# A change to a kernel

A Trainium2 kernel in Tile. Each change is traced through the code before it is run; then its result is given, and at the end why.

## The inputs

From the reference program:

~~~python
kernel_name = 'mk_xattn_ffn_d1_seqx_r4_f78b94'
~~~

The reference program's inputs, by name, type and shape:

~~~text
x: float32 [4, 512, 256]
ctx_1024: float32 [4, 1024, 256]
mask_BxS2_ik0: int32 [4, 1024]
L0_xattn_w_q: float32 [256, 256]
L0_xattn_w_k: float32 [256, 256]
L0_xattn_w_v: float32 [256, 256]
L0_xattn_w_o: float32 [256, 256]
L0_ffn_ln1_weight: float32 [256]
L0_ffn_ln1_bias: float32 [256]
L0_ffn_ln2_weight: float32 [256]
L0_ffn_ln2_bias: float32 [256]
L0_ffn_qkv_weight: float32 [384, 256]
L0_ffn_proj_weight: float32 [256, 256]
L0_ffn_router_weight: float32 [8, 256]
L0_ffn_moe_w1: float32 [8, 256, 512]
L0_ffn_moe_w2: float32 [8, 512, 256]
~~~

## The kernel

This version passes the check below. Parts that the changes do not touch are left out, as marked.

~~~python
from contextlib import ExitStack
import concourse.bass as bass
import concourse.tile as tile
from concourse import mybir
from concourse._compat import with_exitstack
F32 = mybir.dt.float32
I32 = mybir.dt.int32
AF = mybir.ActivationFunctionType
ALU = mybir.AluOpType
AX = mybir.AxisListType
PSUM = bass.MemoryType.PSUM
ENGINE = mybir.EngineType
P = 128
B, S, SK, D = 4, 512, 1024, 256
H, DK, KVH, REP = 16, 16, 4, 4
E, F = 8, 512
NQT = S // P
NKC = SK // P
NC = H // 4
KC = D // P
M = B * NC
EPS = 1e-5
SCALE = 0.25
MASKED = -40000.0
AHEAD = 10
FEW = 0.5
PAIRED = 8 * M - AHEAD
VRING = 12
KRING = 3
ROW = D + E + 1
TOKENS = B * S
FAR = 1.0e6
FIRST, SECOND, TILES, EARLY_ALL = 9, 17, 39, 14
SHARED = 2 * E * KC * F + FIRST * ROW + 2 * D + 2 * S + 3 * D
W1RING = 8
LISTS = (FIRST, SECOND - FIRST, TILES - SECOND)
ORDERED = {ENGINE.PE, ENGINE.Activation, ENGINE.DVE, ENGINE.Pool, ENGINE.SP}
C_ROPE = 0
C_FOLD = C_ROPE + SK
C_ID = C_FOLD + P
C_DEN = C_ID + P
C_SPREAD = C_DEN + NC * H
C_KROWS = C_SPREAD + NC * P
C_QROW = C_KROWS + P
C_MAXROW = C_QROW + P
C_RANK = C_MAXROW + P
C_END = C_RANK + E
class Plan:
    VECTOR = 2.0
    def __init__(self):
        self.pieces = []
    def add(
        self, cost, first, last, f, *args, behind=None, lag=1, also=None, vector=0, slack=0
    ):
        waits = [(n, l) for n, l in ((behind, lag), (also, 1)) if n is not None]
        self.pieces.append([cost, first, last, f, args, waits, None, vector, slack])
        return len(self.pieces) - 1
    def chain(self, first, last, pieces, behind=None, other=()):
        slack = last - first - sum(p[1] for p in pieces)
        at = first
# ... lines 61 to 104 left out
    def length(T, cost, vector):
        if T < 0:
            return 0.1 * (cost + vector)
        own, vectors = (3.3, 2.5) if T < PAIRED else (2.2, 0.0)
        tensor = max(own + cost, 4.0 + 0.2 * cost if T < PAIRED else 0.0)
        late = max(vectors + vector - tensor, 0.0)
        return tensor + 0.7 * late + 0.1 * cost**2 + 0.05 * vector**2
# ... lines 112 to 119 left out
        def change(T, sign, piece):
            c, v = sign * piece[0], sign * piece[7]
            return self.length(T, cost[T] + c, vector[T] + v) - self.length(T, cost[T], vector[T])
# ... lines 123 to 161 left out
):
    nc = tc.nc
    keep = ctx.enter_context(tc.tile_pool(name="keep", bufs=1))
    k2 = ctx.enter_context(tc.tile_pool(name="k2", bufs=2))
    k3 = ctx.enter_context(tc.tile_pool(name="k3", bufs=3))
    psw = ctx.enter_context(tc.tile_pool(name="psw", bufs=4, space=PSUM))
    pss = ctx.enter_context(tc.tile_pool(name="pss", bufs=3, space=PSUM))
    pso = ctx.enter_context(tc.tile_pool(name="pso", bufs=1, space=PSUM))
    ahead = [False]
    def bank(name, maxima=False):
        if ahead[0] and not maxima:
            return pss.tile([P, 512], F32, tag="s", name=name)
        return psw.tile([P, 512], F32, tag="w", name=name)
    ident = keep.tile([P, P], F32, name="ident")
    rank = keep.tile([P, E], F32, name="rank")
    xt = keep.tile([P, B, NQT, D], F32, name="xt")
    wo_sb = keep.tile([P, KC, D], F32, name="wo_sb")
    qkv_sb = keep.tile([P, KC, 384], F32, name="qkv_sb")
    proj_sb = keep.tile([P, KC, D], F32, name="proj_sb")
    router_sb = keep.tile([P, KC, E], F32, name="router_sb")
    ln_sb = keep.tile([P, 4, KC], F32, name="ln_sb")
    power = keep.tile([P, 1], F32, name="power")
    shared = keep.tile([P, SHARED], F32, name="shared")
    given = [0]
    def part(n, size):
        at = [given[0] + size * i for i in range(n)]
        given[0] += n * size
        return [shared[:, a : a + size] for a in at]
    WEIGHTS = E * KC * F
    SLOT = H * 2 * DK
# ... lines 192 to 211 left out
    def turn(ring):
        n = turns[id(ring)] = turns.get(id(ring), -1) + 1
        return ring[n % len(ring)]
    nc.gpsimd.memset(power, -0.5)
    def power_of(v, n, tag, name):
        r = k2.tile([P, n], F32, tag=f"r{tag}", name=f"r{name}")
        nc.gpsimd.tensor_tensor(r, v, power.to_broadcast([P, n]), ALU.pow)
        return r
    def newton(v, r, n, tag, name):
        s = k2.tile([P, n], F32, tag=f"s{tag}", name=f"s{name}")
        nc.vector.scalar_tensor_tensor(s, v, -0.5, r, ALU.mult, ALU.mult)
        nc.vector.tensor_tensor(s, s, r, ALU.mult)
        nc.vector.scalar_tensor_tensor(r, s, 1.5, r, ALU.add, ALU.mult)
    def statistics(src, n, tag, name):
        st = k2.tile([P, n, 6], F32, tag=f"st{tag}", name=f"st{name}")
        mv = k2.tile([P, n, 2], F32, tag=f"mv{tag}", name=f"mv{name}")
        for i in range(n):
            nc.vector.bn_stats(st[:, i, :], src(i))
            nc.vector.bn_aggr(mv[:, i, :], st[:, i, :])
        return mv
    def transposed(dst, src, name, weight=None):
        ps = bank(name)
        for c in range(KC):
            for i in range(2):
                n = 2 * c + i
                nc.tensor.transpose(
                    ps[:, n * P : (n + 1) * P], src(i)[:, c * P : (c + 1) * P], ident
                )
        if weight is None:
            nc.scalar.copy(dst.rearrange("p c m -> p (c m)"), ps)
        else:
            for c in range(KC):
                nc.scalar.activation(
                    dst[:, c, :],
                    ps[:, 2 * c * P : 2 * (c + 1) * P],
                    AF.Identity,
                    bias=ln_sb[:, weight + 1, c : c + 1],
                    scale=ln_sb[:, weight, c : c + 1],
                )
    def wide(name, tag="wide", bufs=2):
        return k2.tile([P, KC, 2 * P], F32, tag=tag, name=name, bufs=bufs)
    def numbers(name, pattern, base, per_partition=0):
        n = 1
        for _, count in pattern:
            n *= count
        i = k2.tile([P, 64], I32, tag="numbers", name=f"{name}_i", bufs=1)
        nc.gpsimd.iota(i[:, 0:n], pattern=pattern, base=base, channel_multiplier=per_partition)
        f = keep.tile([P, n], F32, name=name)
        nc.gpsimd.tensor_copy(f, i[:, 0:n])
        return f
# ... lines 262 to 264 left out
    gate = keep.tile([P, B, NQT, 2], F32, name="gate")
    named = {}
    def prepare():
        named["token"] = numbers("token", [[P, B * NQT]], TOKENS, 1)
        zeros = named["zeros"] = keep.tile([P, ROW], F32, name="zeros")
        nc.gpsimd.memset(zeros, 0.0)
        nc.gpsimd.memset(zeros[:, ROW - 1 : ROW], FAR)
        ones = named["ones"] = keep.tile([P, P], F32, name="ones")
        nc.gpsimd.memset(ones, 1.0)
        before = named["before"] = keep.tile([P, P], F32, name="before")
# ... lines 275 to 280 left out
        base = named["base"] = keep.tile([P, E], F32, name="base")
        nc.gpsimd.tensor_copy(base, base0)
        earlier = named["earlier"] = keep.tile([P, E, E], F32, name="earlier")
        nc.vector.tensor_tensor(
            earlier,
            rank.unsqueeze(1).to_broadcast([P, E, E]),
            rank.unsqueeze(2).to_broadcast([P, E, E]),
            ALU.is_gt,
        )
    def fill(e):
        filled.append(
            nc.sync.dma_start(
                out=table[e * TOKENS : (e + 1) * TOKENS, :].rearrange("(k p) w -> p k w", p=P),
                in_=named["zeros"].unsqueeze(1).to_broadcast([P, TOKENS // P, ROW]),
            )
        )
    def after(inst, others):
        for o in others:
            tc.add_manual_dep(
                inst.ins,
                o.ins.name,
                mybir.DependencyInfo(mybir.DependencyClass.Sync, mybir.DependencyReason.DATA),
                reason="rows of a table",
            )
    keys, values = {}, {}
    HALF = 2 * H
    def norms_of(b, h):
        n = f"n{b}_{h}"
        mv = statistics(lambda i: xt[:, b, 2 * h + i, :], 2, "n", n)
        v = k2.tile([P, 2, 2], F32, tag="vn", name=f"v{n}")
        nc.vector.tensor_scalar(v[:, 0, :], mv[:, :, 1], EPS, None, ALU.add)
        nc.vector.reciprocal(v[:, 1, :], v[:, 0, :])
        nc.vector.tensor_tensor(v[:, 1, :], v[:, 1, :], mv[:, :, 1], ALU.mult)
        nc.vector.tensor_scalar(v[:, 1, :], v[:, 1, :], EPS, None, ALU.add)
        flat = v.rearrange("p a t -> p (a t)")
        return mv, flat, power_of(flat, 4, "n", n)
    def norms_end(b, h, mv, flat, r):
        n = f"{b}_{h}"
        newton(flat, r, 4, "n", f"n{n}")
        both = k2.tile([P, 2], F32, tag="both", name=f"both{n}")
        back = k2.tile([P, 2], F32, tag="back", name=f"back{n}")
        minus = k2.tile([P, 2], F32, tag="minus2", name=f"minus2{n}")
        nc.vector.tensor_tensor(both, r[:, 0:2], r[:, 2:4], ALU.mult)
        nc.vector.tensor_tensor(back, flat[:, 2:4], r[:, 2:4], ALU.mult)
        nc.vector.scalar_tensor_tensor(minus, mv[:, :, 0], -1.0, both, ALU.mult, ALU.mult)
        return both, back, minus
    late = {}
    def products_of(name, b):
        if b < B - 1:
            return k2.tile([P, B - 1, HALF, DK], F32, tag="pr", name=name, bufs=1)
        return late["pool"].tile([P, B, HALF, DK], F32, tag="prlast", name=name, bufs=2)
    def half(b, h):
        n = f"{b}_{h}"
        last = b == B - 1
        mv, *rest = norms_of(b, h)
        yield "D1.7 G1.1"
        both, back, minus = norms_end(b, h, mv, *rest)
        t0 = 2 * h
        if last:
            yield "D1.1!"
        hn = k2.tile([P, 2, D], F32, tag="hn", name=f"hn{n}")
        for i in range(2):
            src = xt[:, b, t0 + i, :]
            of = slice(i, i + 1)
            if last:
                nc.scalar.activation(
                    hn[:, i, :], src, AF.Identity, bias=minus[:, of], scale=both[:, of]
                )
            else:
                nc.vector.tensor_scalar(
                    hn[:, i, :], src, mv[:, i, 0:1], both[:, of], ALU.subtract, ALU.mult
                )
        yield "A1.2!"
        hT = wide(f"hT{n}")
        transposed(hT, lambda i: hn[:, i, :], f"psh{n}", 0)
        yield "P0.5 A1.1!"
        if h == 0:
            keys[b] = keep.tile([P, NQT, KVH * DK], F32, tag=f"keys{b}", name=f"keys{b}")
            values[b] = keep.tile([P, NQT, KVH * DK], F32, tag=f"values{b}", name=f"values{b}")
        q = k2.tile([P, 2, D], F32, tag="q", name=f"q{n}", bufs=1)
        for i in range(2):
            ps = bank(f"psq{n}_{i}")
            for c in range(KC):
                nc.tensor.matmul(
                    ps[:, :384],
                    hT[:, c, i * P : (i + 1) * P],
                    qkv_sb[:, c, :],
                    start=(c == 0),
                    stop=(c == KC - 1),
                )
            nc.scalar.copy(q[:, i, :], ps[:, :D])
            copy = nc.scalar.copy if last else nc.vector.tensor_copy
            copy(keys[b][:, t0 + i, :], ps[:, D : D + KVH * DK])
            copy(values[b][:, t0 + i, :], ps[:, D + KVH * DK : 384])
            yield "P1.3 A0.9!"
        def of_batch(kv, j):
            return (
                kv[j][:, t0 : t0 + 2, :]
                .rearrange("p t (k d) -> p (t k) d", d=DK)
                .unsqueeze(2)
                .to_broadcast([P, 2 * KVH, REP, DK])
            )
        def grouped(x):
            return x.rearrange("p (k r) d -> p k r d", r=REP)
        if b == 0:
# ... lines 386 to 388 left out
            at = k2.tile([P, HALF, DK], F32, tag="at", name=f"at{n}", bufs=1)
            nc.gpsimd.tensor_copy(grouped(at), of_batch(values, 0))
            yield
        else:
            def engine(j):
                return nc.vector if last and j % 2 else nc.gpsimd
# ... lines 395 to 403 left out
            sc = k2.tile([P, B, HALF], F32, tag="sc", name=f"sc{n}")[:, 0 : b + 1, :]
            top = k2.tile([P, HALF], F32, tag="top", name=f"top{n}")
# ... lines 406 to 408 left out
            nc.vector.tensor_reduce(top, by_head, AX.X, ALU.max)
            nc.vector.tensor_tensor(sc, sc, top.unsqueeze(1).to_broadcast(over), ALU.subtract)
            if last:
                yield "D3!"
            nc.scalar.activation(sc, sc, AF.Exp, scale=SCALE)
            yield "A2.9"
            nc.vector.tensor_reduce(top, by_head, AX.X, ALU.add)
            nc.vector.reciprocal(top, top)
            nc.vector.tensor_tensor(sc, sc, top.unsqueeze(1).to_broadcast(over), ALU.mult)
            yield "D1"
            at = k2.tile([P, HALF, DK], F32, tag="at", name=f"at{n}", bufs=1)
            pr = products_of(f"pv{n}", b)
            for j in range(b + 1):
                engine(j).tensor_tensor(
# ... lines 423 to 425 left out
                    .rearrange("p (k r) -> p k r", r=REP)
                    .unsqueeze(3)
                    .to_broadcast([P, 2 * KVH, REP, DK]),
                    ALU.mult,
                )
# ... lines 431 to 438 left out
            for j in range(1, 1 if last else b + 1):
                (nc.vector if b == 2 else nc.gpsimd).tensor_tensor(at, at, pr[:, j], ALU.add)
            yield "D2.2!"
        aT = wide(f"aT{n}")
        rows_of = at.rearrange("p (i h) d -> p i (h d)", i=2)
        transposed(aT, lambda i: rows_of[:, i, :], f"psa{n}")
        yield "P0.5 A0.6!"
        h2 = k2.tile([P, 2, D], F32, tag="h2", name=f"h2{n}", bufs=1)
        for i in range(2):
            ps = bank(f"psp{n}_{i}")
            for c in range(KC):
                nc.tensor.matmul(
                    ps[:, 0:D],
                    aT[:, c, i * P : (i + 1) * P],
# ... lines 453 to 461 left out
        v = k2.tile([P, 2], F32, tag="vm", name=f"vm{n}")
# ... lines 463 to 467 left out
        rows = k2.tile([P, 2, ROW], F32, tag="rows", name=f"rows{n}")
# ... lines 469 to 476 left out
        ps = bank(f"psl{n}")
# ... lines 478 to 487 left out
        lg = k2.tile(small, F32, tag="lg", name=f"lg{n}")
        m = k2.tile([P, 2, 1], F32, tag="m", name=f"m{n}")
# ... lines 490 to 499 left out
        cand = k2.tile(small, F32, tag="cand", name=f"cand{n}")
        left = k2.tile(small, F32, tag="left", name=f"left{n}")
        ranks = rank.unsqueeze(1).to_broadcast(small)
        picks = k2.tile([P, 2, 2, E], F32, tag="picks", name=f"picks{n}")
        def largest(dst, src, k):
            g = gate[:, b, t0 : t0 + 2, k : k + 1]
            nc.vector.tensor_reduce(gate[:, b, t0 : t0 + 2, k], src, AX.X, ALU.max)
            nc.vector.tensor_tensor(cand, src, g.to_broadcast(small), ALU.is_equal)
            nc.vector.tensor_tensor(cand, cand, ranks, ALU.mult)
            nc.vector.tensor_reduce(m, cand, AX.X, ALU.max)
            nc.vector.tensor_tensor(dst, cand, m.to_broadcast(small), ALU.is_equal)
# ... lines 511 to 514 left out
        chosen = k2.tile(small, F32, tag="chosen", name=f"chosen{n}")
# ... lines 516 to 520 left out
        base, before, ones = named["base"], named["before"], named["ones"]
        ps = bank(f"psr{n}")
# ... lines 523 to 529 left out
        place = k2.tile(small, F32, tag="place", name=f"place{n}")
# ... lines 531 to 540 left out
        pos = k2.tile([P, 2, 2], F32, tag="pos", name=f"pos{n}")
        nc.vector.tensor_reduce(pos, picks, AX.X, ALU.add)
        index = k2.tile([P, 2, 2], I32, tag="index", name=f"index{n}")
# ... lines 544 to 551 left out
    def scatter(index, rows, group, name):
        inst = nc.gpsimd.indirect_dma_start(
            out=table,
            out_offset=bass.IndirectOffsetOnAxis(ap=index, axis=0),
            in_=rows,
            in_offset=None,
            bounds_check=E * TOKENS - 1,
            oob_is_err=False,
        )
        tc.declare_no_dep(inst.ins, group=name, reason="each writes rows of its own")
        tc.add_to_no_dep_group(name, inst.ins)
        group.append(inst)
    PARTS = [
# ... lines 565 to 569 left out
    done = keep.tile([P, E], F32, name="done")
    nc.vector.memset(done, 0.0)
    planned = {}
    def in_tiles(dst, n, name):
        ge = k2.tile([P, E, TOKENS // P], F32, tag="sc", name=f"ge{name}")
        over = [P, E, TOKENS // P]
        nc.vector.tensor_tensor(
            ge,
            n.unsqueeze(2).to_broadcast(over),
            named["full"].unsqueeze(1).to_broadcast(over),
            ALU.is_ge,
        )
        nc.vector.tensor_reduce(dst, ge, AX.X, ALU.add)
    def rows_so_far(pool, more, name):
        n = pool.tile([P, E], F32, tag=f"ln{name}", name=f"ln{name}")
        nc.vector.scalar_tensor_tensor(
            n, named["base"], more, named["base0"], ALU.add, ALU.subtract
        )
        return n
    def plan_list(pool, T, name, last):
        base0, count, G = named["base0"], named["count"], 2 * E if last else E
        n = pool.tile([P, G], F32, tag=f"lh{name}", name=f"lh{name}")
# ... lines 592 to 601 left out
        pairs = pool.tile([P, G, G], F32, tag=f"pairs{G}", name=f"pairs{name}")
        nc.vector.tensor_tensor(pairs, earlier, n.unsqueeze(1).to_broadcast([P, G, G]), ALU.mult)
        excl = pool.tile([P, G], F32, tag=f"excl{G}", name=f"excl{name}")
        incl = pool.tile([P, G], F32, tag=f"incl{G}", name=f"incl{name}")
# ... lines 606 to 608 left out
        end = pool.tile([P, 1], F32, tag=f"lend{name}", name=f"lend{name}")
        nc.vector.tensor_scalar(end, incl[:, G - 1 : G], -1.0, None, ALU.add)
        which = pool.tile([P, T], F32, tag=f"which{T}", name=f"which{name}")
        nc.vector.tensor_scalar(which, count[:, 0:T], end, None, ALU.min)
        past = pool.tile([P, T, G + 1], F32, tag=f"past{T}", name=f"past{name}")
# ... lines 614 to 621 left out
        hot = pool.tile([P, T, G], F32, tag=f"hot{T}", name=f"hot{name}")
        nc.vector.tensor_tensor(hot, past[:, :, 0:G], past[:, :, 1:], ALU.subtract)
        v = pool.tile([P, G // E, E], F32, tag=f"lv{name}", name=f"lv{name}")
# ... lines 625 to 634 left out
        if not last:
            step = pool.tile([P, E], F32, tag=f"lstep{name}", name=f"lstep{name}")
# ... lines 637 to 639 left out
            nc.vector.tensor_tensor(done, done, step, ALU.add)
        yield "D2.4"
        sums = pool.tile([P, 3, T], F32, tag=f"sums{T}", name=f"sums{name}")
        temp = pool.tile([P, T, G], F32, tag=f"temp{T}", name=f"temp{name}")
        nc.vector.tensor_tensor(temp, hot, flat.unsqueeze(1).to_broadcast(over), ALU.mult)
        nc.vector.tensor_reduce(sums[:, 0, :], temp, AX.X, ALU.add)
        nc.vector.scalar_tensor_tensor(
# ... lines 647 to 655 left out
        at = pool.tile([P, 3, T], I32, tag=f"list{T}", name=f"list{name}")
        nc.vector.tensor_copy(at, sums)
        beyond = None
        if last:
            beyond = pool.tile([P, T], F32, tag="beyond", name=f"beyond{name}")
# ... lines 661 to 664 left out
        planned[name] = hot[:, :, 0:E], at, beyond
        yield "D2"
    tiles, lists, number = [], {}, {}
    def memory_of(name, what, shape, kind):
        return (keep if name == "a" else late["pool"]).tile(
            shape, kind, tag=f"{what}{name}", name=f"{what}{name}"
        )
    def load_list(name, T, memory):
        hot, at, beyond = planned["c" if name == "d" else name]
        at0 = FIRST if name == "d" else 0
        of = slice(at0, at0 + T)
# ... lines 676 to 685 left out
    def gates(name, i0, i1):
# ... lines 687 to 689 left out
        of = slice(i0, i1)
        T = i1 - i0
        g8 = k2.tile([P, LISTS[2] - FIRST, E], F32, tag="g8", name=f"g8{name}{i0}", bufs=1)[:, 0:T, :]
        to = k2.tile([P, LISTS[2] - FIRST], F32, tag="to", name=f"to{name}{i0}", bufs=1)[:, 0:T]
# ... lines 694 to 703 left out
    def load_row():
        name, _, rows, at, others_ = unloaded.pop(0)
        row = nc.sync.value_load(at, min_val=0, max_val=E * TOKENS - P)
        inst = nc.sync.dma_start(out=rows, in_=table[bass.ds(row, P), :])
        after(inst, others_)
    def load_tiles():
        while len(w1_of) < len(tiles) and len(w1_of) < used[0] + W1RING - (used[0] > 0):
            name, i = tiles[len(w1_of)][0:2]
            for _ in range(1 if name != "d" and i < 4 else 2):
                if unloaded:
                    load_row()
            expert = nc.sync.value_load(tiles[len(w1_of)][4], min_val=0, max_val=(E - 1) * KC)
            w1_of.append(turn(w1_ring).rearrange("p (c f) -> p c f", f=F))
            nc.sync.dma_start(
                out=w1_of[-1],
                in_=moe_w1.rearrange("e (c p) f -> p (e c) f", p=P)[:, bass.ds(expert, KC), :],
            )
    def load_w2(e):
        n = KC * F
        nc.sync.dma_start(
            out=w2_sb[:, e * n : (e + 1) * n].rearrange("p (c f) -> p c f", f=D),
            in_=moe_w2[e].rearrange("(c p) f -> p c f", p=P),
        )
    tc_order = tc.manual_schedule(engines=ORDERED)
    ctx.enter_context(tc_order)
    on, onT, oraw = {}, {}, {}
    def divide(m):
        b, g = divmod(m, NC)
        if g == 0:
            on[b] = keep.tile([P, NQT, D], F32, tag="on", name=f"on{b}")
        ps = bank(f"psd{m}")
        for t in range(NQT):
            nc.tensor.transpose(
                ps[:, t * P : (t + 1) * P], oraw[m][:, t * P : (t + 1) * P], ident
            )
        o = ps.rearrange("p (t j d) -> p t j d", t=NQT, d=2 * DK)
        rec = k2.tile([P, NQT, 4], F32, tag="rec", name=f"rec{m}")
        nc.vector.reciprocal(rec, o[:, :, :, DK])
        nc.vector.tensor_tensor(
            on[b][:, :, 4 * g * DK : 4 * (g + 1) * DK].rearrange("p t (j d) -> p t j d", d=DK),
            o[:, :, :, 0:DK],
            rec.unsqueeze(3).to_broadcast([P, NQT, 4, DK]),
            ALU.mult,
        )
    def transpose_o(b, h):
        onT[b, h] = wide(f"onT{b}_{h}", "onT", 1)
        transposed(onT[b, h], lambda i: on[b][:, 2 * h + i, :], f"pso{b}_{h}")
    def project_o(b, t):
        h, i = divmod(t, 2)
        ps = bank(f"psp{b}_{t}")
        for c in range(KC):
            nc.tensor.matmul(
                ps[:, 0:D],
                onT[b, h][:, c, i * P : (i + 1) * P],
                wo_sb[:, c, :],
                start=(c == 0),
                stop=(c == KC - 1),
            )
        nc.vector.tensor_tensor(xt[:, b, t, :], ps[:, 0:D], xt[:, b, t, :], ALU.add)
    halves = {(b, h): half(b, h) for b in range(B) for h in range(2)}
    with ExitStack() as actx:
        a1 = actx.enter_context(tc.tile_pool(name="a1", bufs=1))
        a2 = actx.enter_context(tc.tile_pool(name="a2", bufs=2))
        wk_sb, wq_sb, wv_sb = (w.rearrange("p (c m) -> p c m", c=KC) for w in w_ring)
        mask_sb = xn_all[0 : B * NKC, 0:P].bitcast(I32)
        kT = [
            kT_even.rearrange("p (g m) -> p g m", g=NC),
            a1.tile([P, NC, SK], F32, name="kT_odd"),
        ]
        rope = kT[1][0 : 2 * DK, 0, :]
        wkp = kT[1][:, 1, :].rearrange("p (c g m) -> p c g m", c=KC, g=NC)
        wqp = kT[1][:, 2, :].rearrange("p (c g m) -> p c g m", c=KC, g=NC)
        ctx_sb = {}
        def load_ctx(b, h):
            ctx_sb[b, h] = turn(ctx_ring).rearrange("p (c s) -> p c s", c=KC)
            nc.sync.dma_start(
                out=ctx_sb[b, h],
                in_=ctxT[b].rearrange("(c p) s -> p c s", p=P)[:, :, h * 512 : (h + 1) * 512],
            )
        nc.scalar.dma_start(out=mask_sb, in_=mask.rearrange("b (k p) -> (b k) p", p=P))
        nc.scalar.dma_start(out=ident, in_=consts[:, C_ID : C_ID + P])
        nc.scalar.dma_start(out=rope, in_=consts[0 : 2 * DK, C_ROPE : C_ROPE + SK])
        nc.sync.dma_start(out=wkp, in_=wk.rearrange("(c p) g m -> p c g m", p=P))
        load_ctx(0, 0)
        nc.sync.dma_start(out=xt[:, 0], in_=x[0].rearrange("(t p) d -> p t d", p=P))
        nc.sync.dma_start(out=wqp, in_=wq.rearrange("(c p) g m -> p c g m", p=P))
        load_ctx(0, 1)
        nc.scalar.dma_start(out=wv_sb, in_=wv.rearrange("(c p) m -> p c m", p=P))
        nc.scalar.dma_start(out=rank, in_=consts[:, C_RANK : C_RANK + E])
        for b in range(1, B):
            nc.sync.dma_start(out=xt[:, b], in_=x[b].rearrange("(t p) d -> p t d", p=P))
        for h in range(H):
            c, r = divmod(DK * h, P)
            g, j = divmod(h, 4)
            nc.sync.dma_start(out=wo_sb[r : r + DK, c, :], in_=wo[g, 32 * j : 32 * j + DK, :])
        nc.sync.dma_start(out=qkv_sb, in_=qkv_w.rearrange("(c p) m -> p c m", p=P))
        for i, v in enumerate((ln1_w, ln1_b, ln2_w, ln2_b)):
            nc.sync.dma_start(out=ln_sb[:, i, :], in_=v.rearrange("(c p) -> p c", p=P))
        nc.sync.dma_start(out=proj_sb, in_=proj_w.rearrange("(c p) m -> p c m", p=P))
        nc.sync.dma_start(out=router_sb, in_=router_w.rearrange("(c p) m -> p c m", p=P))
        def heads(x):
            return x.rearrange("p (h d) -> p h d", d=2 * DK)
        vaug_first = a1.tile([P, NKC, SLOT], F32, name="vaug")
        kaug = [heads(x) for x in kaug_ring]
        vaug = [heads(vaug_first[:, k, :]) for k in range(NKC)] + [heads(x) for x in vaug_last]
        qaug = [
            x.rearrange("p (t h d) -> p t h d", t=NQT, d=2 * DK) for x in (qaug_even, qaug_odd)
        ]
        spots = (kaug + vaug[NKC:]) * 2
# ... lines 813 to 816 left out
        nc.vector.tensor_scalar(keep_, mask_sb, 0.0, None, ALU.not_equal)
        ps = bank("psmask")
        nc.tensor.transpose(ps[:, 0 : B * NKC], keep_, ident[0 : B * NKC, 0 : B * NKC])
        kept = a1.tile([P, B * NKC], F32, name="kept")
        nc.vector.tensor_copy(kept, ps[:, 0 : B * NKC])
        lost = a1.tile([P, B * NKC], F32, name="lost")
        nc.vector.tensor_scalar(lost, kept, 0.0, MASKED, ALU.is_equal, ALU.mult)
        fac = fac_all.rearrange("p (k d) -> p k d", d=2 * DK)
        ps = bank("psfac")
        for kc in range(NKC):
            nc.tensor.transpose(
                ps[:, kc * 2 * DK : (kc + 1) * 2 * DK],
                rope[:, kc * P : (kc + 1) * P],
                ident[0 : 2 * DK, 0 : 2 * DK],
            )
        nc.vector.tensor_copy(fac_all, ps[:, 0 : NKC * 2 * DK])
        def rotate(engine, dst, src, f):
            a = turn(ra_ring).rearrange("p (h d) -> p h d", d=DK)
            r = turn(rb_ring).rearrange("p (h d) -> p h d", d=DK)
            def over(x):
                return x.unsqueeze(1).to_broadcast([P, H, x.shape[-1]])
            engine.tensor_tensor(a, src, over(f[:, 0:DK]), ALU.mult)
            for i in range(2):
                engine.tensor_tensor(
                    r[:, :, i::2],
                    src[:, :, 1 - i :: 2],
                    over(f[:, DK + i : 2 * DK : 2]),
                    ALU.mult,
                )
            engine.tensor_tensor(dst, a, r, ALU.add)
        kfac, xn, xnT, xstat = {}, {}, {}, {}
        def mask_batch(b):
            kfac[b] = turn(kfac_ring).rearrange("p (k d) -> p k d", d=2 * DK)
            nc.gpsimd.tensor_tensor(
                kfac[b],
                fac,
                kept[:, b * NKC : (b + 1) * NKC].unsqueeze(2).to_broadcast([P, NKC, 2 * DK]),
                ALU.mult,
            )
        def context(b, kc, c):
            h, i = divmod(kc, 4)
            return ctx_sb[b, h][:, c, i * P : (i + 1) * P]
        def unpaired(w, c):
            return w[:, c].rearrange("p g (j s d) -> p (g j) s d", s=2, d=DK)[:, :, 0, :]
        def project_k(b, kc):
            if kc == 0:
                mask_batch(b)
            ps = bank(f"psk{b}_{kc}")
            for c in range(KC):
                nc.tensor.matmul(
                    ps[:, 0:D],
                    context(b, kc, c),
# ... lines 869 to 872 left out
            ks = turn(ks_ring).rearrange("p (h d) -> p h d", d=DK)
            nc.scalar.copy(ks, ps[:, 0:D].rearrange("p (h d) -> p h d", d=DK))
            n = b * NKC + kc
            spot = spots[kc] if b == 0 else kaug[n % KRING]
            engine = nc.vector if b == 0 and kc in (1, 3) else nc.gpsimd
            rotate(engine, spot[:, :, 0:DK], ks, kfac[b][:, kc, :])
            engine.tensor_copy(
                spot[:, :, DK + 1], lost[:, n : n + 1].to_broadcast([P, H])
            )
        def transpose_k(b, kc):
            ps = bank(f"pskt{b}_{kc}")
            spot = spots[kc] if b == 0 else kaug[(b * NKC + kc) % KRING]
            for g in range(NC):
                nc.tensor.transpose(
                    ps[:, g * P : (g + 1) * P],
                    spot[:, 4 * g : 4 * g + 4, :].rearrange("p j d -> p (j d)"),
                    ident,
                )
            nc.scalar.copy(
                kT[b % 2][:, :, kc * P : (kc + 1) * P], ps.rearrange("p (g m) -> p g m", m=P)
            )
# ... lines 894 to 907 left out
        def statistics_x(b, h):
            n = f"x{b}_{h}"
            mv = statistics(lambda i: xt[:, b, 2 * h + i, :], 2, "x", n)
            v = k2.tile([P, 2], F32, tag="vx", name=f"v{n}")
            minus = k2.tile([P, 2], F32, tag="minus", name=f"minus{n}")
            nc.vector.tensor_scalar(v, mv[:, :, 1], EPS, None, ALU.add)
            nc.vector.tensor_scalar(minus, mv[:, :, 0], -1.0, None, ALU.mult)
            xstat[b, h] = minus, v, power_of(v, 2, "x", n)
# ... lines 916 to 929 left out
        def transpose_x(b, h):
            xnT[b, h] = xnT_all.rearrange("p (c m) -> p c m", c=KC)
            transposed(xnT[b, h], lambda i: xn[b, h][:, i, :], f"psx{b}_{h}")
        def project_q(b, t):
            h, i = divmod(t, 2)
            if t == 0:
                nc.gpsimd.memset(qaug[b % 2][:, :, :, DK : DK + 1], 0.0)
            ps = bank(f"psq{b}_{t}")
            for c in range(KC):
                nc.tensor.matmul(
                    ps[:, 0:D],
                    xnT[b, h][:, c, i * P : (i + 1) * P],
# ... lines 942 to 945 left out
            qs = turn(ks_ring).rearrange("p (h d) -> p h d", d=DK)
            nc.scalar.copy(qs, ps[:, 0:D].rearrange("p (h d) -> p h d", d=DK))
            engine = nc.vector if b == 0 and t in (1, 2) else nc.gpsimd
            rotate(engine, qaug[b % 2][:, t, :, 0:DK], qs, fac[:, t, :])
        q1, q2, mx, av, ex = {}, {}, {}, {}, {}
        def transpose_q(m, with_maximum):
            b, g = divmod(m, NC)
            name = f"qt{1 + with_maximum}_{m}"
            q = a2.tile([P, S], F32, tag="q2", name=name) if with_maximum else turn(q1_ring)
            ps = bank(f"ps{name}")
            for t in range(NQT):
                nc.tensor.transpose(
                    ps[:, t * P : (t + 1) * P],
                    qaug[b % 2][:, t, 4 * g : 4 * g + 4, :].rearrange("p j d -> p (j d)"),
                    ident,
                )
            if with_maximum:
                nc.vector.tensor_copy(q, ps)
            else:
                nc.scalar.copy(q, ps)
            (q2 if with_maximum else q1)[m] = q
        def maximum(m, c, j):
            b, g = divmod(m, NC)
            t, h = divmod(c, 2) if m else (c % NQT, c // NQT)
            if m not in mx:
                mx[m] = a2.tile([P, NQT, 4, 2], F32, tag="mx", name=f"mx{m}")
            rows = slice(32 * j, 32 * j + 32)
            ps = bank(f"psm{m}_{c}_{j}", True)
            nc.tensor.matmul(
                ps,
                q1[m][rows, t * P : (t + 1) * P],
# ... lines 977 to 981 left out
        def maxima_done(m):
            b, g = divmod(m, NC)
            nc.vector.tensor_reduce(
                qaug[b % 2][:, :, 4 * g : 4 * g + 4, DK], mx[m], AX.X, ALU.max, negate=True
            )
        def numerators(m, kc, j, own=True):
            b, g = divmod(m, NC)
            rows = slice(32 * j, 32 * j + 32)
            name = f"pss{m}_{kc}_{j}"
            ps = pss.tile([P, 512], F32, tag="s", name=name) if own else bank(name)
            nc.tensor.matmul(
                ps,
                kT[b % 2][rows, g, kc * P : (kc + 1) * P],
# ... lines 995 to 998 left out
            ex[m, kc, j] = a2.tile([P, S], F32, tag="ex", name=f"ex{m}_{kc}_{j}", bufs=8)
            nc.scalar.activation(ex[m, kc, j], ps, AF.Exp, scale=SCALE)
        def products(m, kc, first, end):
            b, g = divmod(m, NC)
            if kc == 0 and first == 0:
                av[m] = pso.tile([P, S], F32, tag="av", name=f"av{m}")
            for j in range(4):
                x = ex.pop((m, kc, j)) if end == S else ex[m, kc, j]
                over = slice(first, end)
                nc.tensor.matmul(
                    av[m][32 * j : 32 * j + 32, over],
                    vaug[(b * NKC + kc) % VRING][:, 4 * g + j, :],
                    x[:, over],
                    start=(kc == 0),
                    stop=(kc == NKC - 1 and end == S),
                )
            if kc == NKC - 1 and end == S:
                oraw[m] = k2.tile([P, S], F32, tag="oraw", name=f"oraw{m}", bufs=1)
                nc.scalar.copy(oraw[m], av[m])
        def compact(dst, src):
            for c in range(KC):
                nc.gpsimd.tensor_copy(
                    dst[:, c].rearrange("p (h d) -> p h d", d=DK), unpaired(src, c)
                )
        plan = Plan()
        START, END = -AHEAD, 8 * M + 1
        chain, queries = (), {}
        divided = [
            plan.add(
                0.45, 8 * m + 9, 8 * m + 10, divide, m, vector=0.7, slack=0 if m % NC == NC - 1 else 4
            )
            for m in range(M - 1)
        ]
        for b in range(B):
            first = 32 * b - 32
            if b:
                turned, projected = [], []
                for kc in range(NKC):
                    p = plan.add(
                        0.86,
                        first + (6 if kc > 3 else 1),
                        first + 4 + 11 * kc // 5,
                        project_k,
                        b,
                        kc,
                        behind=projected[-1] if kc else None,
                        also=turned[kc - KRING] if kc >= KRING else None,
                        slack=15 - 11 * kc // 5,
                    )
                    projected.append(p)
                    turned.append(
                        plan.add(
                            0.45,
                            first,
# ... lines 1053 to 1055 left out
                            kc,
                            behind=p,
                            lag=2,
                            slack=15 - 11 * kc // 5,
                        )
                    )
                q = x = None
                for h in range(2):
                    p = plan.add(0, first + 1, first + 3 + 3 * h, statistics_x, b, h, vector=1.4)
                    p = plan.add(
                        0,
                        first + 4,
# ... lines 1068 to 1070 left out
                        h,
                        behind=p,
                        lag=2,
                        also=x,
                        vector=0.5,
                    )
                    x = p = plan.add(
                        0.45, first, first + 12 + 3 * h, transpose_x, b, h, behind=p, lag=2, also=q
                    )
                    for t in (2 * h, 2 * h + 1):
                        q = p = queries[b] = plan.add(
                            0.86, first, first + 13 + 3 * h + t % 2, project_q, b, t, behind=p
                        )
            v = None
            for kc in range(NKC):
                start = 32 * b - 10 + kc if kc >= 4 else kc if b == 1 else 32 * b - 34 + kc
                start = max(start, START + 1)
                last = min(32 * b + kc - 2, 8 * M - 31)
                v = p = plan.add(0.86, start, last, project_v, b, kc, behind=v, lag=0)
                k = projected[kc] if b else None
                if kc == 3 and b + 1 < B:
                    plan.add(0, start, 32 * b + 2, load_ctx, b + 1, 1, behind=p, lag=0, also=k)
                if kc == 7 and b + 2 < B:
                    plan.add(0, start, 32 * b + 6, load_ctx, b + 2, 0, behind=p, lag=0, also=k)
            if b == B - 1:
                continue
            p = divided[b * NC + NC - 1]
            for h in range(2):
                q = plan.add(0.45, 32 * b + 34, 32 * b + 36 + h, transpose_o, b, h, behind=p)
                for t in (2 * h, 2 * h + 1):
                    p = plan.add(
                        0.86, 32 * b + 35, 32 * b + 38 + h, project_o, b, t, behind=q, vector=0.4
                    )
            for h in range(2):
                start = 32 * b + (40 if b < 2 else 38) + 4 * h
                parts = PARTS
                if b == 2:
                    parts = parts[: -1 - 5 * h]
                parts = [(cost, lag, vector, next, (halves[b, h], None)) for cost, lag, vector in parts]
                last = start + (28, 34, 0)[b] if b < 2 else END - 2 + h
                chain = plan.chain(start, last, parts, behind=p, other=chain)
                p = None
            if b == 1:
                lists_due = chain[-1]
        for m in range(M):
            if m:
                plan.add(
                    0.45,
                    8 * m - AHEAD - 7,
# ... lines 1120 to 1122 left out
                    False,
                    behind=queries.get(m // NC),
                    lag=2,
                )
            plan.add(0.45, 8 * m - 2, 8 * m - 2, transpose_q, m, True, vector=0.7)
        plan.add(0, START, START, load_ctx, 1, 0)
        plan.add(0, START + 7, START + 7, prepare)
        for e in range(E):
            plan.add(0, 2 + 5 * e, 2 + 5 * e, fill, e)
        first_list = plan_list(keep, FIRST, "a", False)
        p = lists_due
        for n in range(3):
            p = plan.add(0, START, END - 10, next, first_list, None, behind=p, vector=1.8)
        p = plan.add(0, 8 * M - 8, END - 2, load_list, "a", FIRST, rows_a, behind=p)
        for e in range(E):
            plan.add(0, 8 * M - 30 + 2 * e, 8 * M - 29 + 2 * e, load_w2, e)
        steps = plan.spread(START, END)
        nc.gpsimd.memset(qaug[0][:, :, :, DK:], 0.0)
        nc.gpsimd.memset(qaug[0][:, :, :, DK + 1 : DK + 2], 1.0)
# ... lines 1142 to 1164 left out
        def others_memory():
            compact(wk_sb, wkp)
            compact(wq_sb, wqp)
            for v in vaug[NKC:]:
                nc.gpsimd.memset(v[:, :, DK:], 1.0)
            nc.gpsimd.memset(qaug[1][:, :, :, DK:], 0.0)
            nc.gpsimd.memset(qaug[1][:, :, :, DK + 1 : DK + 2], 1.0)
# ... lines 1172 to 1181 left out
        for T in range(START, END):
            ahead[0] = T < 0
            n, kc = divmod(T, 8)
            m, c = divmod(T + AHEAD, 8)
            if m >= M:
                for j in range(4):
                    if n < M:
                        numerators(n, kc, j, own=j < 2)
                if T - 1 < 8 * M:
                    products(*divmod(T - 1, 8), 0, S)
            for half_ in range(2 if m < M else 0):
                for i in range(2):
# ... lines 1194 to 1209 left out
    epool = ctx.enter_context(tc.tile_pool(name="experts", bufs=1))
    late["pool"] = epool
    earlier = late["earlier"] = epool.tile([P, 2 * E, 2 * E], F32, name="earlier2")
# ... lines 1213 to 1222 left out
    start = late["start"] = epool.tile([P, 2 * E], F32, name="start")
# ... lines 1224 to 1226 left out
        ps = bank(f"psxe{k}")
# ... lines 1228 to 1238 left out
    def expert_up(k, part):
        if part == 0:
            ps_of[k] = pss.tile([P, F], F32, tag="s", name=f"psu{k}")
        for f in range(2 * part, 2 * part + 2):
            of = slice(f * P, (f + 1) * P)
            for c in range(KC):
                nc.tensor.matmul(
                    ps_of[k][:, of],
                    w1_of[k][:, c, of],
# ... lines 1248 to 1256 left out
    def expert_down(k, c):
        if c == 0:
            weights_of[k] = nc.tensor.value_load(tiles[k][3], min_val=0, max_val=(E - 1) * KC * F)
            ps_of[k] = pso.tile([P, 512], F32, tag="av", name=f"psy{k}")[:, 0:D]
        for f in range(2 * c, 2 * c + 2):
            nc.tensor.matmul(
                ps_of[k],
                h_of[k][:, f * P : (f + 1) * P],
# ... lines 1265 to 1271 left out
        y = turn(y_ring)
        nc.scalar.copy(y, ps_of[k])
        for n in range(0 if k < early else 1, 1 if k < SECOND else 2):
            inst = nc.gpsimd.indirect_dma_start(
# ... lines 1276 to 1286 left out
    def final(b):
        y = epool.tile([P, 2, NQT, D], F32, tag="prlast", name=f"y{b}", bufs=2)
        table_of, last = given_rows[b == B - 1], b == B - 1
        many = 1 if last else 2
        for t in range(0, NQT, many):
            for k in range(2):
                row = k * TOKENS + b * S + t * P
# ... lines 1294 to 1299 left out
        yield "G4"
        for t in range(NQT):
            y0, y1, x_ = y[:, 0, t, :], y[:, 1, t, :], xt[:, b, t, :]
            g0, g1 = (gate[:, b, t, k : k + 1] for k in range(2))
# ... lines 1304 to 1310 left out
                yield "D1.6"
    early = SECOND + EARLY_ALL
    ENDS = {"a": (FIRST,), "b": (LISTS[1],), "c": (2, 5, FIRST), "d": (4, 8, LISTS[2] - FIRST)}
    def second():
        yield from halves[2, 0]
        yield from halves[2, 1]
        yield from plan_list(epool, LISTS[1], "b", False)
        load_list("b", LISTS[1], epool.tile([P, LISTS[1] * ROW], F32, name="rows_b"))
        in_tiles(start[:, E:], rows_so_far(epool, P - 1.0, "till"), "till")
        nc.vector.tensor_copy(start[:, 0:E], done)
    def third():
        divide(M - 1)
        yield "A0.7 P0.5 D0.8!"
        for h in range(2):
            transpose_o(B - 1, h)
            yield "P0.5 A0.6!"
            for t in (2 * h, 2 * h + 1):
                project_o(B - 1, t)
            yield "P1.7 D0.5!"
            begin(halves[B - 1, h], "c")
    def last_list():
        yield from plan_list(epool, LISTS[2], "c", True)
        load_list("c", FIRST, rows_a)
        rest = LISTS[2] - FIRST
        load_list("d", rest, epool.tile([P, rest * ROW], F32, name="rows_d"))
    def finals():
        for b in range(B - 1):
            yield from final(b)
    clock = dict.fromkeys("PADG", 0.0)
    HOP, EARLY = 0.15, 2.5
    going = {}
    def passed(work):
        at = clock["P"]
        for together in work.rstrip("!").split():
            ends = []
            for item in together.split("|"):
                clock[item[0]] = max(clock[item[0]], at) + float(item[1:])
                ends.append(clock[item[0]])
            at = max(ends) + HOP
        return at if work.endswith("!") else at - EARLY
    def begin(work, name=None):
        going[work] = clock["P"], name
    def others():
        for work in list(going):
            while work in going and going[work][0] <= clock["P"]:
                name = going[work][1]
                done = next(work, None)
                if done is None:
                    del going[work]
                    if name == "c" and not any(n == "c" for _, n in going.values()):
                        begin(last_list())
                else:
                    going[work] = passed(done), name
    PIECES = (
        (1, expert_up, (0,), "P0.9"),
        (1, expert_up, (1,), "P0.9 A0.65"),
        (0, expert_x, (), "P0.25 A0.8"),
        (2, expert_down, (0,), "P0.9"),
        (2, expert_down, (1,), "P0.9 A0.5 G1.3"),
    )
    begin(third())
# ... lines 1372 to 1374 left out
    while going or n < len(tiles) + 2:
        if n < len(tiles) or not going:
            for behind, piece, args, work in PIECES:
                k = n - behind
                if not 0 <= k < len(tiles):
                    continue
# ... lines 1381 to 1393 left out
    for _ in final(B - 1):
        pass
def _constants():
# ... lines 1397 to 1403 left out
    for j in range(4):
        for d in range(DK):
# ... lines 1406 to 1408 left out
            c[a, C_FOLD + a] = c[r, C_FOLD + a] = 1.0
            for g in range(NC):
                c[4 * g + j, C_SPREAD + g * P + a] = 1.0
        for g in range(NC):
            c[32 * j + DK, C_DEN + g * H + 4 * g + j] = 1.0
        one, mask = 32 * j + DK, 32 * j + DK + 1
# ... lines 1415 to 1418 left out
def _paired(w):
    import numpy as np
    v = w.reshape(NC, 4, DK // 2, 2, D)
    return np.ascontiguousarray(
        np.stack([v, v[:, :, :, ::-1]], 2).reshape(NC, P, D).transpose(2, 0, 1)
    )
# ... lines 1425 to 1448 left out
def kernel(**inputs):
# ... lines 1450 to 1454 left out
    for name, a in _laid_out(inputs).items():
        a = np.ascontiguousarray(a)
        arrays[f"in_{name}_dram"] = a
        args.append(
            nc.dram_tensor(
# ... lines 1460 to 1462 left out
    args.append(nc.dram_tensor("out_0_dram", (B, S, D), F32, kind="ExternalOutput").ap())
# ... lines 1464 to 1468 left out
~~~

## The check

Each version is built for the chip and then run in the instruction-level simulator with its race detector on. The run must end, and the outputs must be finite and agree with the reference within bounds. A version can fail by a data race, a semaphore race, a deadlock, NaN or inf, wrong values, a read of memory that it has not written, or a refusal by the build. The simulator fills memory that was never written with NaN and refuses most reads of bytes that still belong to an earlier tile. Tile gives a tile its slot at its first write; tiles of one tag take their slots in the order in which the code first writes them, while other ready work may be reordered; a deadlock over slots is found when the kernel is built.

## Change 1, to the kernel above

~~~diff
--- before.py
+++ after.py
@@ -727,34 +727,32 @@
     tc_order = tc.manual_schedule(engines=ORDERED)
     ctx.enter_context(tc_order)
     on, onT, oraw = {}, {}, {}
+    def squares(dst, src):
+        nc.vector.transpose(dst, src)
     def divide(m):
         b, g = divmod(m, NC)
+        c, i = divmod(g, 2)
         if g == 0:
-            on[b] = keep.tile([P, NQT, D], F32, tag="on", name=f"on{b}")
-        ps = bank(f"psd{m}")
-        for t in range(NQT):
-            nc.tensor.transpose(
-                ps[:, t * P : (t + 1) * P], oraw[m][:, t * P : (t + 1) * P], ident
-            )
-        o = ps.rearrange("p (t j d) -> p t j d", t=NQT, d=2 * DK)
-        rec = k2.tile([P, NQT, 4], F32, tag="rec", name=f"rec{m}")
-        nc.vector.reciprocal(rec, o[:, :, :, DK])
+            onT[b] = keep.tile([P, KC, S], F32, tag="onT", name=f"onT{b}")
+        if i == 0:
+            on[b, c] = keep.tile([P, S], F32, tag="on", name=f"on{b}_{c}")
+        o = oraw[m].rearrange("p (q d) -> p q d", d=2 * DK)
+        rec = k2.tile([P, S // 32], F32, tag="rec", name=f"rec{m}")
+        nc.vector.reciprocal(rec, o[:, :, DK])
         nc.vector.tensor_tensor(
-            on[b][:, :, 4 * g * DK : 4 * (g + 1) * DK].rearrange("p t (j d) -> p t j d", d=DK),
-            o[:, :, :, 0:DK],
-            rec.unsqueeze(3).to_broadcast([P, NQT, 4, DK]),
+            on[b, c].rearrange("p (q i d) -> p q i d", i=2, d=DK)[:, :, i, :],
+            o[:, :, 0:DK],
+            rec.unsqueeze(2).to_broadcast([P, S // 32, DK]),
             ALU.mult,
         )
-    def transpose_o(b, h):
-        onT[b, h] = wide(f"onT{b}_{h}", "onT", 1)
-        transposed(onT[b, h], lambda i: on[b][:, 2 * h + i, :], f"pso{b}_{h}")
+        if i:
+            squares(onT[b][:, c, :], on[b, c])
     def project_o(b, t):
-        h, i = divmod(t, 2)
         ps = bank(f"psp{b}_{t}")
         for c in range(KC):
             nc.tensor.matmul(
                 ps[:, 0:D],
-                onT[b, h][:, c, i * P : (i + 1) * P],
+                onT[b][:, c, t * P : (t + 1) * P],
                 wo_sb[:, c, :],
                 start=(c == 0),
                 stop=(c == KC - 1),
@@ -793,8 +791,8 @@
         for b in range(1, B):
             nc.sync.dma_start(out=xt[:, b], in_=x[b].rearrange("(t p) d -> p t d", p=P))
         for h in range(H):
-            c, r = divmod(DK * h, P)
             g, j = divmod(h, 4)
+            c, r = g // 2, 2 * DK * j + DK * (g % 2)
             nc.sync.dma_start(out=wo_sb[r : r + DK, c, :], in_=wo[g, 32 * j : 32 * j + DK, :])
         nc.sync.dma_start(out=qkv_sb, in_=qkv_w.rearrange("(c p) m -> p c m", p=P))
         for i, v in enumerate((ln1_w, ln1_b, ln2_w, ln2_b)):
@@ -1014,7 +1012,7 @@
                 )
             if kc == NKC - 1 and end == S:
                 oraw[m] = k2.tile([P, S], F32, tag="oraw", name=f"oraw{m}", bufs=1)
-                nc.scalar.copy(oraw[m], av[m])
+                squares(oraw[m], av[m])
         def compact(dst, src):
             for c in range(KC):
                 nc.gpsimd.tensor_copy(
@@ -1025,7 +1023,13 @@
         chain, queries = (), {}
         divided = [
             plan.add(
-                0.45, 8 * m + 9, 8 * m + 10, divide, m, vector=0.7, slack=0 if m % NC == NC - 1 else 4
+                0,
+                8 * m + 9,
+                8 * m + 10,
+                divide,
+                m,
+                vector=1.3 if m % 2 else 0.6,
+                slack=0 if m % NC == NC - 1 else 4,
             )
             for m in range(M - 1)
         ]
@@ -1095,12 +1099,11 @@
             if b == B - 1:
                 continue
             p = divided[b * NC + NC - 1]
-            for h in range(2):
-                q = plan.add(0.45, 32 * b + 34, 32 * b + 36 + h, transpose_o, b, h, behind=p)
-                for t in (2 * h, 2 * h + 1):
-                    p = plan.add(
-                        0.86, 32 * b + 35, 32 * b + 38 + h, project_o, b, t, behind=q, vector=0.4
-                    )
+            q = p
+            for t in range(NQT):
+                p = plan.add(
+                    0.86, 32 * b + 34, 32 * b + 38 + t // 2, project_o, b, t, behind=q, vector=0.4
+                )
             for h in range(2):
                 start = 32 * b + (40 if b < 2 else 38) + 4 * h
                 parts = PARTS
@@ -1320,10 +1323,8 @@
         nc.vector.tensor_copy(start[:, 0:E], done)
     def third():
         divide(M - 1)
-        yield "A0.7 P0.5 D0.8!"
+        yield "D2.1!"
         for h in range(2):
-            transpose_o(B - 1, h)
-            yield "P0.5 A0.6!"
             for t in (2 * h, 2 * h + 1):
                 project_o(B - 1, t)
             yield "P1.7 D0.5!"
~~~

### Trace

1. The diff, hunk by hunk.
 - `squares` is new: a VectorE transpose.
 - `divide` drops its PSUM bank `psd{m}` and four TensorE transposes. `on` becomes `[P, S]` per `(b, c)`, `onT` becomes a `keep` tile `[P, KC, S]` per batch, and `rec` becomes `[P, 16]`.
 - `transpose_o` is removed, and `project_o` reads `onT[b][:, c, t * P : (t + 1) * P]`.
 - The `wo_sb` loads use new rows `c, r`.
 - `oraw[m]` is written by VectorE instead of ScalarE.
 - Plan costs change, the `transpose_o` pieces go, and `project_o` follows the last divide directly.
 - `third` loses two calls and their yields.

2. Is `squares(oraw[m], av[m])` a legal operand pair? The source is PSUM fp32 `[128, 512]`, one bank, and the destination is SBUF `[128, 512]`. The Trainium skill's VectorE page says its transpose gives independently transposed 32×32 blocks and not a full transpose, and the DMA page asks that both dimensions divide by 32; 128 and 512 do. VectorE may read PSUM at any dtype, and this is its only PSUM input. The skill states no fp32 limit for this path, though its timing is for bf16. Some doubt remains about the builder's dtype check, but nothing printed refuses it.

3. What lands in `oraw`? `products` writes `av[m][32 * j : 32 * j + 32, over]` from `vaug[...][:, 4 * g + j, :]`, 32 wide, so row 32j+d holds head (g, j), feature d, and row 32j+16 holds the denominator. Block (j, q) transposed puts av[32j+d, 32q+r] at oraw[32j+r, 32q+d]. So partition 32j+r, group q, is token 32q+r of head j. With `o = oraw[m].rearrange("p (q d) -> p q d", d=2 * DK)`, `o[:, :, DK]` is that token's denominator, for that same head. The shapes [P,16] and `rec` [P, 16] agree.

4. Are all 32 rows of each block of `av` written? For each j the matmul output spans 32 partitions, over `slice(0, S)` in the printed call, with columns DK onward filled by memset as in `v[:, :, DK:], 1.0`. The previous `nc.scalar.copy(oraw[m], av[m])` read the same whole tile. Nothing new is read.

5. Trace `divide` for g = 0, 1, 2, 3.
 - g=0 gives c=0, i=0: `onT[b]` and `on[b,0]` are named, and columns 32q+0..15 are written.
 - g=1 gives c=0, i=1: columns 32q+16..31 are written, then `squares(onT[b][:, 0, :], on[b,0])`.
 - g=2 and g=3 do the same for c=1.

 All 512 columns of `on[b,c]` exist before the transpose reads them. The multiply has operands [P,16,16] throughout, both inputs in SBUF from partition 0, so no quadrant difference arises.

6. Does the second transpose match `wo_sb`? onT[32j+16i+d, c, 32q+r] equals on[32j+r, 32q+16i+d], the head (2c+i, j) at token 32q+r. The load uses `c, r = g // 2, 2 * DK * j + DK * (g % 2)`, that is row 32j+16i of chunk g//2. Head h=0 gives g=0, j=0, r=0. h=6 gives g=1, j=2, c=0, r=80. h=15 gives g=3, j=3, c=1, r=112. The 16 heads cover 8 rows of 16 in each chunk, so every row is written, and source `wo[g, 32 * j : 32 * j + DK, :]` is unchanged. Columns `t * P` pick tokens 128t..128t+127, matching `xt[:, b, t, :]`. The contraction agrees.

7. Does `oraw` with bufs=1 deadlock on ordered engines? products(m, 7) runs at T=8m+8. divide(m-1) has `8 * (m-1) + 9` to `+10`, so 8m+1 to 8m+2, plus at most 4 if slack is a delay. It is issued before the next write; for m=15 the write is at T=128, and divide(14) is at 121 to 126. The reader and the writer are now both VectorE, with the reader first in its stream.

8. Does `av` (bufs=1) block? av[m+1] is first written at T=8m+9, after `squares` was issued at T=8m+8. The matmul waits on VectorE instead of ScalarE; Tile generates that semaphore, and the transpose's own inputs are earlier matmuls. No later instruction is needed for it. The same ordering protects the bank from a collision with the next `start` matmul.

9. Tag "on", one slot: on[b,1] is first written in divide(4b+2), at 32b+25 or later. The last reader of on[b,0] is the transpose in divide(4b+1), planned for 32b+17 to 32b+18 (at most +4). It is issued earlier on VectorE.

10. Tag "onT", one slot: onT[b] is first written in divide(4b+1), from T=32b+17. The last reader of onT[b-1] is project_o(b-1, 3), due by 32(b-1)+39 = 32b+7. For b=3 these are 113 and 103. The order holds, so neither a cycle nor stale bytes follow. The name `onT[b]` is made at g=0, but its slot comes at first write.

11. Could `project_o` run before both chunks of `onT`? It is `behind=q` with q = `divided[b * NC + NC - 1]`, window 32b+33 to 32b+34, slack 0. At lag 1 that leaves room up to 38 or 39. In program order it follows the write of chunk 1. For b=3, `third` calls `divide(M - 1)` before `project_o(B - 1, t)`, and the dependency is then Tile's.

12. Does a half read `xt` before its projection? The chain waits on the last p, t=3. For b=0 and 1 the start is 40 against a latest 39. For b=2, half 0 starts at 102 and t=0,1 may be as late as 102. These pieces were not tied to t=3 before either, and their windows' ends are unchanged. Order inside one T depends on `spread` and the partly unseen loop; the pieces are added before the chain. Half 1 starts at 106, after 103. No new exposure is printed.

13. In `third`, the removed yields carried only scheduling weight. half(3, h) is begun after its two `project_o` calls, so its `xt` is issued first.

14. Space: `on` falls from 4096 to 2048 bytes, `onT` goes from 2048 in `k2` to 4096 in `keep`, and `rec` stays 64 bytes. The net is zero. No printed line still names `transpose_o` or `onT[b, h]`.

15. Weighing: layouts, weight rows, slots and order all close. The riskiest access is the VectorE transpose of fp32 PSUM into `oraw`; its block semantics match `o[:, :, DK]` and the `wo_sb` rows chosen by `c, r = g // 2, ...`. The remaining risk is a builder dtype rule or unseen placement in `spread`. The forecast is a pass.

Verdict before the run: it passes the check (chance of passing: 84 in 100).

### Result

The version deadlocked.

~~~text
DeadlockException: Deadlock detected!
Tile q3_1_7313 (needed by I-7317, InstTensorCopy from kernel.py::371) is waiting for a slot of tag 'q' of pool 'k2' (bufs=1); all of that tag's slots are held by q3_0_7306.
If the tiles on a line above must be live at the same time, raise bufs= for their tag or give some of them another tag.
  line 1465, in kernel: with tile.TileContext(nc) as tc:
~~~

## Trying a fix

The message says that q3_1 (7313) waits for the one slot of tag 'q', held by q3_0 (7306). I-7317 is q3_1's first write. Counting tile, bank, two matmuls and three copies from 7306 reaches 7312, so half(3, 1) named its q right after half(3, 0)'s pass i=0. The pass i=1 still has to write q3_0 by `nc.scalar.copy(q[:, i, :], ps[:, :D])`, behind I-7317 on the ordered Activation queue: a cycle. Nothing but modelled time kept the halves apart. The change removed `yield "P0.5 A0.6!"`, which lay between `begin` of half 0 and of half 1 in `third`. A repair can order half 1 behind half 0's uses of q. Holding half 1 at its top leaves it without any tile, needs no space, and still counts it in `going` as "c".

~~~diff
--- before.py
+++ after.py
@@ -333,4 +333,6 @@
         n = f"{b}_{h}"
         last = b == B - 1
+        while last and h and "scored" not in late:
+            yield "P0!"
         mv, *rest = norms_of(b, h)
         yield "D1.7 G1.1"
@@ -410,4 +412,5 @@
             nc.vector.tensor_tensor(sc, sc, top.unsqueeze(1).to_broadcast(over), ALU.subtract)
             if last:
+                late["scored"] = True
                 yield "D3!"
             nc.scalar.activation(sc, sc, AF.Exp, scale=SCALE)
~~~

Half (3, 1) now starts only once half (3, 0) has issued both q copies and the score maximum, so q3_1's write follows every likely reader of q3_0. No bytes are added. The risks are the left-out lines: a later reader of q, an idle branch of the last loop that must advance the clock, and a collision on `at` or `h2` with half 2. The wait leaves half 1 many steps behind, so a pass is likely. Chance of passing: 77 in 100.

The patched version passed the check.

The run confirms that holding `half(3, 1)` behind the score maximum of `half(3, 0)` removes the deadlock; the patched version was not run on a chip. The patch cures the fault with more order than needed: the norms, `hn` and `hT` of half 1 wait too, though the message names `q` alone. That no later left-out line reads `q` was a guess. Tags `at` and `h2` have one slot and no wait of their own.

## Why change 1 failed

The rule comes from the code and the message: an in-order engine must not meet a slot's next writer before an access of the present holder that stands later on that same engine, or that waits for an instruction later on it, when the writer has no other slot to take. In the passing kernel no dependency kept the second half of the last batch away from `q`. Two waited yields between the two `begin` calls in `third` did, and the change left one, `"P1.7 D0.5!"`.

On a chip. The build stops while the instructions are being ordered, so no program exists and nothing reaches a chip.

On a chip. The build stops while the instructions are being ordered, so no program exists and nothing reaches a chip.

The trace in hindsight. Step 13 went wrong: "the removed yields carried only scheduling weight". It checked `xt` alone and took a shift in timing to be harmless. But `others` compares the returned times with `clock["P"]` to decide which generator emits next, and with ordered engines that emission order is the program. Step 15's claim that slots and order all close is false for the same reason.

Step 12 also slipped, without bearing on this failure. Before the change, `project_o` for t=2 and t=3 was behind `transpose_o(b, 1)`, which was behind `project_o` for t=1, so t=1 was tied to t=3 and t=0 was not; the diff cut that link.

Steps 7 to 10 checked the one-slot `oraw`, `av`, `on` and `onT`, but no step visited the one-slot tags inside `half`, `q`, `at` and `h2` among them. The printed code showed the hazard: the loop that fills `q` has `yield "P1.3 A0.9!"` inside it, so a half can be suspended with `q` half written. The space and layout counts in steps 3 to 6 and 14 recount correctly.

To carry over. When a change removes or alters yields that pace interleaved generators on manually ordered engines, check each tag whose slots the generators together can fill, one-slot tags first: look for a yield between a holder's first write and last access, where another generator's first write could be emitted.
